# A change to a kernel

A Trainium2 kernel in raw Bass. Each change is traced through the code before it is run; then its result is given, and at the end why.

## The inputs

From the reference program:

~~~python
kernel_name = 'mk_macaron_d1_jaxref_r8_d34b66'
~~~

The reference program's inputs, by name, type and shape:

~~~text
L0_attn_hidden_states: float32 [1, 2048, 512]
L0_attn_Wq: float32 [4096, 512]
L0_attn_Wk: float32 [1024, 512]
L0_attn_Wv: float32 [1024, 512]
L0_attn_Wo: float32 [512, 4096]
L0_attn_Wg: float32 [4096, 512]
L0_attn_Win: float32 [32, 512]
L0_attn_dt_bias: float32 [32]
L0_attn_A_log_bias: float32 [32]
L0_attn_gnorm_w: float32 [128]
L0_ffn_router_weight: float32 [64, 512]
L0_ffn_router_bias: float32 [64]
L0_ffn_expert_bias: float32 [64, 512]
~~~

## The kernel

This version passes the check below. Parts that the changes do not touch are left out, as marked.

~~~python
from contextlib import ExitStack
import numpy as np
import concourse.bass as bass
from concourse import mybir
F32 = mybir.dt.float32
BF16 = mybir.dt.bfloat16
ALU = mybir.AluOpType
ACT = mybir.ActivationFunctionType
AX = mybir.AxisListType
P = 128
HID = 512
KT = HID // P
H, KVH = 32, 8
G = H // KVH
L = 2048
NCH = L // P
BLK = 4
TB = BLK * P
NB = L // TB
NE = 64
TOPK = 8
EPS = 1e-5
FAR = 1.0e30
GW = G * P
NPIECE = 2 + 3 * G
PK, PQ, PV_, PG, PO = 0, 1, 1 + G, 2 + G, 2 + 2 * G
NFILL = 2 + 2 * G
PEEL = 3
FILLS = {0: {"A": 0, "B": 1, "C": 2}, 1: {"A": 3, "B": 4, "C": 5}, 2: {"A": 6, "B": 7}, 3: {"A": 8, "B": 9}}
FILL_BANK = (0, 1, 2, 1, 0, 1, 2, 0, 2, 1)
OUT_BANK = (0, 2, 1, 2)
OUT_BANK_END = {10: 1, 11: 2, 12: 0, 13: 1, 14: 0, 15: 1}
AFTER_FILL = {0: 3, 1: 2, 3: 2, 5: 2, 7: 3, 8: 2}
AFTER_FILL_PEELED = {0: 3, 1: 3, 2: 3, 3: 2, 4: 4, 5: 2, 6: 4, 7: 3}
HI = {9: (0, 1), 10: (2, 3), 11: (4, 5), 12: (6, 7), 13: (8, 9), 17: (10, 11), 18: (12, 13)}
LO_POOL = {n: HI[n][:1] for n in HI}
LO_DVE = {n: HI[n][1:] for n in HI}
LOADS = {3: (0, 1), 9: (2, 3), 10: (4, 5), 11: (6, 7), 12: (8, 9), 13: (10, 11), 17: (12, 13)}
POOL_LO = [i for n in sorted(LO_POOL) for i in LO_POOL[n]]
DVE_LO = [i for n in sorted(LO_DVE) for i in LO_DVE[n]]
def steps(last):
    return range(PEEL, NCH if last else NCH + PEEL)
def weights_at(when, n, last):
    return () if last else when.get(n if n >= PEEL else n + NCH, ())
def filled(n, last):
    return {} if last and n // BLK == NB - 1 else FILLS[n % BLK]
def use_of(b, item):
    return NFILL * b + item
def z_turn(n, last=False):
# ... lines 50 to 55 left out
def out_bank(n, last):
    return OUT_BANK_END[n] if last and n in OUT_BANK_END else OUT_BANK[(n + 2) % BLK]
def cs_event(n):
    return n - (n + 1) // NCH
def in_event(n):
    return n - n // NCH - 1
def build(nc, x, cos, sin, masks, wall, rwt, rb, eb2, wint, dtb, alog, gn, out):
    rows_dram = nc.dram_tensor("rows_dram", (NCH, KVH, GW), F32).ap()
    with ExitStack() as ctx:
        def sb(name, shape, dt=F32):
            return ctx.enter_context(nc.sbuf_tensor(name, shape, dt))
        class Sem:
            def __init__(self, name, per=0, before=0, free=0):
                self.sem = ctx.enter_context(nc.semaphore(name))
                self.per, self.base, self.free = per, before + free, free
            def at(self, g, idx):
                assert self.base + idx >= 0 or (isinstance(g, int) and g * self.per + self.base + idx >= 0), "waits are above zero"
                return g * self.per + (self.base + idx + 1)
        ACC = sb("ACC", [P, NCH, HID])
        XTH = sb("XTH", [P, KT, L], BF16)
        XTL = sb("XTL", [P, KT, L], BF16)
        COS = sb("COS", [P, L])
        SIN = sb("SIN", [P, L])
        WH = sb("WH", [P, NPIECE, HID], BF16)
        WL = sb("WL", [P, NPIECE, HID], BF16)
        STAGE = sb("STAGE", [P, 2, HID])
        EG = sb("EG", [P, NCH * H])
        WJ = sb("WJ", [P, NCH * H])
        DT = sb("DT", [P, NCH * H])
        DCH = sb("DCH", [P, NCH * H])
        NG = sb("NG", [P, NCH * H])
        ROWS = sb("ROWS", [P, 2, GW])
        AFTER = sb("AFTER", [P, P])
        IDF = sb("IDF", [P, P])
        IDB = sb("IDB", [P, P], BF16)
        HALF = sb("HALF", [P, G])
        EPSC = sb("EPSC", [P, G])
        GNH = sb("GNH", [P, 1])
        RWT = sb("RWT", [P, KT, NE])
        RB = sb("RB", [P, NE])
        EBH = sb("EBH", [P, HID], BF16)
        EBL = sb("EBL", [P, HID], BF16)
        BS = sb("BS", [P, 2, BLK, 6])
        MV = sb("MV", [P, 2, BLK, 2])
        VE = sb("VE", [P, 2, BLK])
        RSTD = sb("RSTD", [P, 2, BLK])
        NMR = sb("NMR", [P, 2, BLK])
        BANK = [ctx.enter_context(nc.psum_tensor(f"B{i}", [P, 512], F32)) for i in range(8)]
        RING = (BANK[0], BANK[1], BANK[3])
        B_S, B_PV, B_IN, B_CS, B_T = BANK[2], *BANK[4:8]
        LOGITS, TURNED, MIX, DOTS = BANK[0], BANK[1], BANK[2:6], BANK[6]
        def memory(stack, tensors):
            return [stack.enter_context(nc.sbuf_tensor(name, shape, dt)) for name, shape, dt in tensors]
        with ExitStack() as over:
            MASKS, ONES, DTB, ALOG, SPD, GF, NGT = memory(over, (
                ("MASKS", [P, 3, P], F32), ("ONES", [P, P], F32), ("DTB", [P, H], F32), ("ALOG", [P, H], F32),
                ("SPD", [P, 2, 7, BLK * H], F32), ("GF", [P, NCH * H], F32), ("NGT", [P, NB, P], F32)))
        PF = sb("PF", [P, GW])
        PH = sb("PH", [P, 2, GW], BF16)
        PL = sb("PL", [P, 2, GW], BF16)
        WVF = sb("WVF", [P, G, P])
        WVH = sb("WVH", [P, GW], BF16)
        WVL = sb("WVL", [P, GW], BF16)
        YF = sb("YF", [P, GW])
        SS = sb("SS", [P, G])
        RM = sb("RM", [P, G])
        RR = sb("RR", [P, G])
        ZTH = sb("ZTH", [P, 2, GW], BF16)
        ZTL = sb("ZTL", [P, 2, GW], BF16)
        ST = sb("ST", [P, GW])
        STH = sb("STH", [P, GW], BF16)
        STL = sb("STL", [P, GW], BF16)
        with ExitStack() as over:
            (XN, XNT, LG, MX, MR, NM, EX, SUM, MK, WU, S8, RC, HRC, WS, WN, WHL, WT, WINF, WINH, WINL,
             EBF, GN) = memory(over, (
                ("XN", [P, 2, BLK, HID], F32), ("XNT", [P, BLK, HID], F32),
                ("LG", [P, BLK, NE], F32), ("MX", [P, BLK, TOPK], F32), ("MR", [P, BLK, NE], F32), ("NM", [P, BLK], F32),
                ("EX", [P, BLK, NE], F32), ("SUM", [P, BLK], F32), ("MK", [P, BLK, NE], F32), ("WU", [P, BLK, NE], F32),
                ("S8", [P, BLK], F32), ("RC", [P, BLK], F32), ("HRC", [P, BLK], F32), ("WS", [P, BLK], F32),
                ("WN", [P, BLK, NE], F32), ("WHL", [P, BLK, 2 * NE], BF16), ("WT", [P, BLK, P], BF16),
                ("WINF", [P, KT, H], F32), ("WINH", [P, KT, H], BF16), ("WINL", [P, KT, H], BF16),
                ("EBF", [P, HID], F32), ("GN", [P, 1], F32)))
        QS = sb("QS", [P, 2, TB])
        QF = sb("QF", [P, G, TB])
        QH = sb("QH", [P, 2, G, TB], BF16)
        QL = sb("QL", [P, 2, G, TB], BF16)
        KH = sb("KH", [P, 2, TB], BF16)
        KL = sb("KL", [P, 2, TB], BF16)
        KDH = sb("KDH", [P, 2, TB], BF16)
        KDL = sb("KDL", [P, 2, TB], BF16)
        VF = sb("VF", [P, 2, TB])
        VH = sb("VH", [P, 2, TB], BF16)
        VL = sb("VL", [P, 2, TB], BF16)
        G2 = sb("G2", [P, BLK + 1, GW])
        KF = sb("KF", [P, TB])
        LTF, TRIF = MASKS[:, 0, :], MASKS[:, 1, :]
        ring_full = Sem("ring_full", NB * NFILL)
        ring_free = Sem("ring_free", NB * NFILL)
        out_full = Sem("out_full", NCH, free=2)
        out_free = Sem("out_free", NCH, free=1)
# ... lines 156 to 176 left out
        inter_read = Sem("inter_read", NCH - 1, free=1)
# ... lines 178 to 180 left out
        st_ready = Sem("st_ready", NCH - 1, free=1)
# ... lines 182 to 194 left out
        f_bs, f_xn = ([Sem(f"{n}{w}", 4) for w in range(2)] for n in ("f_bs", "f_xn"))
        f_tp, f_xnt, f_lg, f_mx, f_mr, f_nm, f_ex = (Sem(n, k) for n, k in (
            ("f_tp", 4), ("f_xnt", 4), ("f_lg", 1), ("f_mx", 1), ("f_mr", 1), ("f_nm", 1), ("f_ex", 1)))
        f_gate, f_l = Sem("f_gate", 9), Sem("f_l", 1)
        f_wt, f_wtc, f_mix, f_ax, f_acc = (Sem(n, k) for n, k in (
            ("f_wt", 1), ("f_wtc", 1), ("f_mix", 4), ("f_ax", 4), ("f_acc", 4)))
        f_tp2, f_xth, f_xtl = (Sem(n, 4) for n in ("f_tp2", "f_xth", "f_xtl"))
        d_dot, d_x, d_abs, d_e, d_e2, d_g, d_cum, d_exp, d_wj, d_turned, d_rows = (Sem(n, 1) for n in (
            "d_dot", "d_x", "d_abs", "d_e", "d_e2", "d_g", "d_cum", "d_exp", "d_wj", "d_turned", "d_rows"))
        d_sent, after_ready = Sem("d_sent"), Sem("after_ready")
# ... lines 205 to 224 left out
        def _(sp):
# ... lines 226 to 258 left out
            def step(g, n, last):
                if not (last and n >= NCH - 3):
                    load_rows(g, n + 3)
                for i in weights_at(LOADS, n, last):
                    load_piece(g + 1 if n >= PEEL else g, i, g)
# ... lines 264 to 270 left out
            for k in range(NB - 1):
                sp.wait_ge(f_acc.sem, f_acc.at(NB + k, 3))
                sp.dma_start(out[k], ACC[:, k * BLK:(k + 1) * BLK, :]).then_inc(out_sent.sem, 16)
            for i in range(BLK):
                sp.wait_ge(f_acc.sem, f_acc.at(2 * NB - 1, i))
                sp.dma_start(out[NB - 1][:, i, :], ACC[:, (NB - 1) * BLK + i, :]).then_inc(out_sent.sem, 16)
            sp.wait_ge(out_sent.sem, 16 * (NB - 1 + BLK))
        def chunks_of(f):
            return ACC[:, f % NB * BLK:(f % NB + 1) * BLK, :]
        def dve_stats(dve, w, f, chunks=range(BLK)):
            if w == 0 and f < NB:
                dve.wait_ge(x_landed[f].sem, 16)
            if w == 1:
                dve.wait_ge(f_acc.sem, f_acc.at(f, 3))
            if f:
                dve.wait_ge(f_nmr[w].sem, f_nmr[w].at(f - 1, 0))
            A = chunks_of(f)
            for i in chunks:
                nc.vector.bn_stats(BS[:, w, i, :], A[:, i, :]).then_inc(f_bs[w].sem, 1)
            if BLK - 1 not in chunks:
                return
            dve.wait_ge(f_bs[w].sem, f_bs[w].at(f, BLK - 1))
            for i in range(BLK):
                ins = nc.vector.bn_aggr(MV[:, w, i, :], BS[:, w, i, :])
            ins.then_inc(f_mv[w].sem, 1)
        def pool_rstd(pool, w, f):
            pool.wait_ge(f_mv[w].sem, f_mv[w].at(f, 0))
            if f:
                pool.wait_ge(f_xn[w].sem, f_xn[w].at(f - 1, 3))
            nc.gpsimd.tensor_tensor(VE[:, w, :], MV[:, w, :, 1], EPSC[:, :], ALU.add)
            nc.gpsimd.tensor_scalar(NMR[:, w, :], MV[:, w, :, 0], -1.0, None, ALU.mult).then_inc(f_ve[w].sem, 1)
            pool.wait_ge(f_ve[w].sem, f_ve[w].at(f, 0))
            nc.gpsimd.tensor_tensor(RSTD[:, w, :], VE[:, w, :], HALF[:, 0:BLK], ALU.pow).then_inc(f_rstd[w].sem, 1)
            pool.wait_ge(f_rstd[w].sem, f_rstd[w].at(f, 0))
            nc.gpsimd.tensor_tensor(NMR[:, w, :], NMR[:, w, :], RSTD[:, w, :], ALU.mult).then_inc(f_nmr[w].sem, 1)
        def act_normalise(act, w, f):
            act.wait_ge(f_nmr[w].sem, f_nmr[w].at(f, 0))
            if w == 1:
                act.wait_ge(f_ax.sem, f_ax.at(f, 3))
            elif 2 <= f < NB + 2:
                act.wait_ge(f_tp2.sem, f_tp2.at(min(f - 2, NB - 1), 3))
            elif f >= NB + 2:
                act.wait_ge(f_acc.sem, f_acc.at(f - 2, 3))
            A = chunks_of(f)
            for i in range(BLK):
                nc.scalar.activation(XN[:, f % 2, i, :], A[:, i, :], ACT.Identity, bias=NMR[:, w, i:i + 1],
                                     scale=RSTD[:, w, i:i + 1]).then_inc(f_xn[w].sem, 1)
        def pe_turn(pe, f):
            for i in range(BLK):
                pe.wait_ge(f_xn[0].sem, f_xn[0].at(f, i))
                if 2 <= f < NB:
                    pe.wait_ge(f_xtl.sem, f_xtl.at(f - 2, i))
                elif f >= NB + 2:
                    pe.wait_ge(f_ax.sem, f_ax.at(f - 2, i))
                elif f % NB:
                    pe.wait_ge(f_xnt.sem, f_xnt.at(f - 1, i))
                for k in range(KT):
                    ins = nc.tensor.transpose(MIX[i][:, k * P:(k + 1) * P], XN[:, f % 2, i, k * P:(k + 1) * P], IDF[:, :])
                ins.then_inc(f_tp.sem, 1)
        def act_turned(act, f):
            for i in range(BLK):
                act.wait_ge(f_tp.sem, f_tp.at(f, i))
                nc.scalar.activation(XNT[:, i, :], MIX[i][:, :], ACT.Copy).then_inc(f_xnt.sem, 1)
        def pe_logits(pe, f):
            if f:
                pe.wait_ge(f_l.sem, f_l.at(f - 1, 0))
            for i in range(BLK):
                pe.wait_ge(f_xnt.sem, f_xnt.at(f, i))
                for k in range(KT):
                    ins = nc.tensor.matmul(LOGITS[:, i * NE:(i + 1) * NE], XNT[:, i, k * P:(k + 1) * P], RWT[:, k, :],
                                           start=(k == 0), stop=(k == KT - 1))
            ins.then_inc(f_lg.sem, 1)
        def dve_gate(dve, f):
            dve.wait_ge(f_lg.sem, f_lg.at(f, 0))
            nc.vector.tensor_tensor(LG[:, :, :], LOGITS[:, 0:BLK * NE].rearrange("p (b e) -> p b e", b=BLK),
                                    RB[:, None, :].broadcast_to([P, BLK, NE]), ALU.add).then_inc(f_l.sem, 1)
            dve.wait_ge(f_l.sem, f_l.at(f, 0))
            for i in range(BLK):
                ins = nc.vector.max(MX[:, i, :], LG[:, i, :])
            ins.then_inc(f_mx.sem, 1)
            dve.wait_ge(f_mx.sem, f_mx.at(f, 0))
            nc.vector.tensor_scalar(NM[:, :], MX[:, :, 0], -1.0, None, ALU.mult).then_inc(f_nm.sem, 1)
            for i in range(BLK):
                ins = nc.vector.match_replace(MR[:, i, :], MX[:, i, :], LG[:, i, :], -3.0e38)
            ins.then_inc(f_mr.sem, 1)
            dve.wait_ge(f_mr.sem, f_mr.at(f, 0))
            nc.vector.tensor_tensor(MK[:, :, :], LG[:, :, :], MR[:, :, :], ALU.not_equal).then_inc(f_gate.sem, 1)
            dve.wait_ge(f_gate.sem, f_gate.at(f, 0))
            dve.wait_ge(f_ex.sem, f_ex.at(f, 0))
            nc.vector.tensor_reduce(SUM[:, :], EX[:, :, :], AX.X, ALU.add).then_inc(f_gate.sem, 1)
            nc.vector.tensor_tensor(WU[:, :, :], MK[:, :, :], EX[:, :, :], ALU.mult).then_inc(f_gate.sem, 1)
            dve.wait_ge(f_gate.sem, f_gate.at(f, 1))
            nc.vector.reciprocal(RC[:, :], SUM[:, :]).then_inc(f_gate.sem, 1)
            dve.wait_ge(f_gate.sem, f_gate.at(f, 2))
            nc.vector.tensor_reduce(S8[:, :], WU[:, :, :], AX.X, ALU.add).then_inc(f_gate.sem, 1)
            dve.wait_ge(f_gate.sem, f_gate.at(f, 3))
            nc.vector.tensor_scalar(HRC[:, :], RC[:, :], 0.5, None, ALU.mult).then_inc(f_gate.sem, 1)
            dve.wait_ge(f_gate.sem, f_gate.at(f, 5))
            nc.vector.tensor_tensor(WN[:, :, :], WU[:, :, :], HRC[:, :, None].broadcast_to([P, BLK, NE]), ALU.mult).then_inc(f_gate.sem, 1)
            nc.vector.tensor_tensor(WS[:, :], S8[:, :], HRC[:, :], ALU.mult)
            dve.wait_ge(f_gate.sem, f_gate.at(f, 6))
            nc.vector.tensor_copy(WHL[:, :, 0:NE], WN[:, :, :]).then_inc(f_gate.sem, 1)
            dve.wait_ge(f_gate.sem, f_gate.at(f, 7))
            nc.vector.tensor_tensor(WHL[:, :, NE:2 * NE], WN[:, :, :], WHL[:, :, 0:NE], ALU.subtract).then_inc(f_gate.sem, 1)
        def act_exp(act, f):
            act.wait_ge(f_nm.sem, f_nm.at(f, 0))
            act.wait_ge(f_l.sem, f_l.at(f, 0))
            for i in range(BLK):
                ins = nc.scalar.activation(EX[:, i, :], LG[:, i, :], ACT.Exp, bias=NM[:, i:i + 1])
            ins.then_inc(f_ex.sem, 1)
        def pe_weights(pe, f):
            pe.wait_ge(f_gate.sem, f_gate.at(f, 8))
            WTP = TURNED[:, 0:256].bitcast(BF16)
            for i in range(BLK):
                ins = nc.tensor.transpose(WTP[:, i * P:(i + 1) * P], WHL[:, i, :], IDB[:, :])
            ins.then_inc(f_wt.sem, 1)
        def act_weights(act, f):
            act.wait_ge(f_wt.sem, f_wt.at(f, 0))
            nc.scalar.activation(WT[:, :, :], TURNED[:, 0:256].bitcast(BF16).rearrange("p (b t) -> p b t", b=BLK),
                                 ACT.Copy).then_inc(f_wtc.sem, 1)
        def pe_mix(pe, f):
            pe.wait_ge(f_wtc.sem, f_wtc.at(f, 0))
            for i in range(BLK):
                if (f + 1) % NB:
                    pe.wait_ge(f_xnt.sem, f_xnt.at(f + 1, i))
                nc.tensor.matmul(MIX[i][:, :], WT[:, i, :], EBH[:, :], start=True, stop=False)
                nc.tensor.matmul(MIX[i][:, :], WT[:, i, :], EBL[:, :], start=False, stop=True).then_inc(f_mix.sem, 1)
        def dve_scaled(dve, f):
            A = chunks_of(f)
            dve.wait_ge(f_xn[0].sem, f_xn[0].at(f, 3))
            for i in range(BLK):
                nc.vector.scalar_tensor_tensor(A[:, i, :], XN[:, f % 2, i, :], WS[:, i:i + 1], A[:, i, :],
                                               ALU.mult, ALU.add).then_inc(f_ax.sem, 1)
        def dve_add(dve, f):
            A = chunks_of(f)
            for i in range(BLK):
                dve.wait_ge(f_ax.sem, f_ax.at(f, i))
                dve.wait_ge(f_mix.sem, f_mix.at(f, i))
                nc.vector.tensor_tensor(A[:, i, :], A[:, i, :], MIX[i][:, :], ALU.add).then_inc(f_acc.sem, 1)
        def dve_mixed(dve, f):
            dve.wait_ge(f_xn[0].sem, f_xn[0].at(f, 3))
            for i in range(BLK):
                dve.wait_ge(f_mix.sem, f_mix.at(f, i))
                nc.vector.scalar_tensor_tensor(XN[:, f % 2, i, :], XN[:, f % 2, i, :], WS[:, i:i + 1], MIX[i][:, :],
                                               ALU.mult, ALU.add).then_inc(f_ax.sem, 1)
        def pool_sum(pool, f, i):
            pool.wait_ge(f_ax.sem, f_ax.at(f, i))
            A = chunks_of(f)
            nc.gpsimd.tensor_tensor(A[:, i, :], A[:, i, :], XN[:, f % 2, i, :], ALU.add).then_inc(f_acc.sem, 1)
        def pe_turn2(pe, f):
            for i in range(BLK):
                pe.wait_ge(f_xn[1].sem, f_xn[1].at(f, i))
                pe.wait_ge(f_acc.sem, f_acc.at(f, i))
                for k in range(KT):
                    ins = nc.tensor.transpose(MIX[i][:, k * P:(k + 1) * P], XN[:, f % 2, i, k * P:(k + 1) * P], IDF[:, :])
                ins.then_inc(f_tp2.sem, 1)
        def pe_dt(pe, f):
            for i in range(BLK):
# ... lines 429 to 435 left out
        def act_turned2(act, f):
            for i in range(BLK):
                act.wait_ge(f_tp2.sem, f_tp2.at(f, i))
                nc.scalar.activation(XTH[:, :, f * TB + i * P:f * TB + (i + 1) * P],
                                     MIX[i][:, :].rearrange("p (k t) -> p k t", k=KT), ACT.Copy).then_inc(f_xth.sem, 1)
        def dve_turned2(dve, f):
            for i in range(BLK):
                dve.wait_ge(f_xth.sem, f_xth.at(f, i))
                tok = f * TB + i * P
                nc.vector.tensor_tensor(XTL[:, :, tok:tok + P], MIX[i][:, :].rearrange("p (k t) -> p k t", k=KT),
                                        XTH[:, :, tok:tok + P], ALU.subtract).then_inc(f_xtl.sem, 1)
        BH = BLK * H
        SPX, SPA, SPE, SP2, SPR, SPS, SPY = (SPD[:, :, i, :] for i in range(7))
# ... lines 449 to 510 left out
        def _(pe):
# ... lines 512 to 623 left out
            def turn_z(g, n, last=False):
                pe.wait_ge(turn_free.sem, turn_free.at(g, z_turn(n, last) - 1))
                pe.wait_ge(z_ready.sem, z_ready.at(g, n))
                for h in range(G):
                    ins = nc.tensor.transpose(B_T[:, h * P:(h + 1) * P], YF[:, h * P:(h + 1) * P], IDF[:, :])
                ins.then_inc(zt_full.sem, 1)
            def project_out(g, n, last=False):
                step_n = n + 2
                into = RING[out_bank(n, last)]
                if last and step_n // BLK >= NB - 1:
                    pe.wait_ge(ring_free.sem, ring_free.at(g, use_of(NB - 1, NFILL - 1)))
                    pe.wait_ge(out_free.sem, out_free.at(g, n - 2))
                else:
                    b = step_n // BLK
                    before = {0: use_of(b + 1, PK), 1: use_of(b + 1, PQ + 1), 2: use_of(b + 1, PV_), 3: use_of(b + 1, PG + 2)}[step_n % BLK]
                    pe.wait_ge(ring_free.sem, ring_free.at(g, before))
                pe.wait_ge(zth_ready.sem, zth_ready.at(g, n))
                pe.wait_ge(turn_free.sem, turn_free.at(g, z_turn(n, last)))
                for h in range(G):
                    if n % NCH == 0:
                        pe.wait_ge(wh_ready.sem, wh_ready.at(g, n // NCH * NPIECE + PO + h))
                        signal, k = wl_of(PO + h)
                        pe.wait_ge(signal.sem, signal.at(g, n // NCH * signal.per + k))
                    c = slice(h * P, (h + 1) * P)
                    ins = mm3(into[:, :], ZTH[:, n % 2, c], ZTL[:, n % 2, c], WH[:, PO + h, :], WL[:, PO + h, :], h == 0, h == G - 1)
                ins.then_inc(out_full.sem, 1)
# ... lines 650 to 658 left out
            def step(g, n, last):
                b, s = divmod(n, BLK)
                def slot(x):
                    if x in filled(n, last):
                        fill(g, b + 1, filled(n, last)[x], n, b == NB - 1, g + 1)
                if not (last and n == NCH - 1):
                    scores(g, n + 1)
                slot("A")
                read_state(g, n)
                if n:
                    turn_z(g, n - 1, last)
                attend(g, n)
                if s == 1 and n >= 2:
                    project_out(g, n - 2, last)
                slot("B")
                slot("C")
                if s == 2 and filled(n, last):
                    turn_keys(g, b + 1)
                if s != 1 and n >= 2:
                    project_out(g, n - 2, last)
            for n in range(PEEL):
                step(0, n, False)
            with pe.Fori(0, KVH - 1) as g:
                for n in steps(False):
                    step(g, n, False)
            for n in steps(True):
                step(KVH - 1, n, True)
            turn_z(KVH - 1, NCH - 1, True)
            project_out(KVH - 1, NCH - 2, True)
            pe_turn(pe, NB)
            project_out(KVH - 1, NCH - 1, True)
            pe.wait_ge(out_free.sem, out_free.at(KVH - 1, NCH - 2))
            pe_logits(pe, NB)
            for f in range(NB, 2 * NB):
                if f + 1 < 2 * NB:
                    pe_turn(pe, f + 1)
                if f == NB:
                    pe.wait_ge(out_free.sem, out_free.at(KVH - 1, NCH - 1))
                pe_weights(pe, f)
                pe_mix(pe, f)
                if f + 1 < 2 * NB:
                    pe_logits(pe, f + 1)
        @block.scalar
        def _(act):
            for signal in (decay_ready, ph_ready, qh_ready, ss_ready, sth_ready, wvh_ready):
                act.sem_inc(signal.sem, signal.free)
            act.wait_ge(c_landed.sem, 16 * 9)
            nc.scalar.activation(EBH[:, :], EBF[:, :], ACT.Copy).then_inc(const_act.sem, 1)
            nc.scalar.activation(WINH[:, :, :], WINF[:, :, :], ACT.Copy).then_inc(const_act.sem, 1)
            nc.scalar.activation(ALOG[:, :], ALOG[:, :], ACT.Exp).then_inc(a_ready.sem, 1)
            def split_hi(g, i):
                act.wait_ge(w_landed[i % 2].sem, g * (NPIECE // 2 * 16) + (i // 2 + 1) * 16)
                nc.scalar.activation(WH[:, i, :], STAGE[:, i % 2, :], ACT.Copy).then_inc(wh_ready.sem, 1)
# ... lines 712 to 742 left out
            def keys_hi(g, b):
                act.wait_ge(kt_full.sem, kt_full.at(g, b))
                act.wait_ge(cs_full.sem, cs_full.at(g, cs_event(4 * (b - 1) - 1)))
                nc.scalar.activation(KDH[:, b % 2, :], B_T[:, :], ACT.Copy).then_inc(kdh_ready.sem, 1)
# ... lines 747 to 825 left out
            def step(g, n, last):
# ... lines 827 to 830 left out
                def slot(x):
                    item = now[x]
                    if item < PV_:
                        swap(g, b + 1, item, use_of(b + 1, item))
                    elif item == PV_:
                        values(g, b + 1, use_of(b + 1, item))
                    else:
                        gate(g, b + 1, item - PG, use_of(b + 1, item))
                def next_weights():
                    for i in weights_at(HI, n, last):
                        if n >= PEEL:
                            last_use(g, n, i)
                        split_hi(g + 1 if n >= PEEL else g, i)
                if nxt:
                    p_hi(g, n + 1)
                if s == 1 and now:
                    hi(g, b + 1, back["B"])
# ... lines 848 to 878 left out
                    slot("C")
                if s == 2 and now:
                    keys_hi(g, b + 1)
            for n in range(PEEL):
                step(0, n, False)
            with act.Fori(0, KVH - 1) as g:
                for n in steps(False):
                    step(g, n, False)
            for n in steps(True):
                step(KVH - 1, n, True)
            act_normalise(act, 0, NB)
            zt_hi(KVH - 1, NCH - 1)
            act_turned(act, NB)
            act_normalise(act, 0, NB + 1)
            for f in range(NB, 2 * NB):
                act_exp(act, f)
                if NB + 1 < f + 1 < 2 * NB:
                    act_normalise(act, 0, f + 1)
                if f + 1 < 2 * NB:
                    act_turned(act, f + 1)
                act_weights(act, f)
        @block.gpsimd
        def _(pool):
            for signal in (pl_ready, ql_ready, wvf_ready, wvl_ready, rm_ready):
                pool.sem_inc(signal.sem, signal.free)
            nc.gpsimd.memset(HALF[:, :], -0.5).then_inc(const_pool.sem, 1)
            nc.gpsimd.memset(EPSC[:, :], EPS).then_inc(const_pool.sem, 1)
            pool.wait_ge(const_pool.sem, 2)
            def split_lo(g, i):
# ... lines 908 to 975 left out
            def step(g, n, last):
                b, s = divmod(n, BLK)
                now = filled(n, last)
                nxt = not (last and n == NCH - 1)
                def sine(x):
                    times_sin(g, b + 1, now[x])
                def next_lo():
                    for i in weights_at(LO_POOL, n, last):
                        split_lo(g + 1 if n >= PEEL else g, i)
                if nxt:
                    p_lo(g, n + 1)
                    weighted_v(g, n + 1)
                if s == 1 and now:
                    lo(g, b + 1, FILLS[0]["A"])
                if s == 2 and now:
                    lo(g, b + 1, FILLS[1]["A"])
                    lo(g, b + 1, FILLS[1]["B"])
                if s < 2 and now:
                    sine("A")
                if n % NCH == 2:
                    next_lo()
                if not (last and n >= NCH - 2):
                    mask_rows(g, n + 2)
                inv_rms(g, n)
                if s == 0 and now:
                    sine("B")
                if nxt:
                    wv_lo(g, n + 1)
                if s == 1 and now:
                    sine("B")
                if s == 0 and now:
                    sine("C")
                if n % NCH != 2:
                    next_lo()
            for n in range(PEEL):
                step(0, n, False)
            with pool.Fori(0, KVH - 1) as g:
                for n in steps(False):
                    step(g, n, False)
            for n in steps(True):
                step(KVH - 1, n, True)
            pool_rstd(pool, 0, NB)
            pool_rstd(pool, 0, NB + 1)
            for f in range(NB, 2 * NB):
                if f + 2 < 2 * NB:
                    pool_rstd(pool, 0, f + 2)
                for i in range(BLK if f + 1 < 2 * NB else 0):
                    pool_sum(pool, f, i)
        @block.vector
        def _(dve):
# ... lines 1026 to 1145 left out
            def add_out(g, n, last=False):
                dve.wait_ge(out_full.sem, out_full.at(g, n))
                nc.vector.tensor_tensor(ACC[:, n % NCH, :], ACC[:, n % NCH, :], RING[out_bank(n, last)][:, :], ALU.add).then_inc(out_free.sem, 1)
# ... lines 1149 to 1163 left out
            def step(g, n, last):
# ... lines 1165 to 1169 left out
                def slot(x):
                    if now[x] < PV_:
                        times_cos(g, b + 1, now[x], use(now[x]))
                    else:
                        silu2(g, b + 1, now[x] - PG, use(now[x]))
                def next_lo():
                    for i in weights_at(LO_DVE, n, last):
                        w_lo(g + 1 if n >= PEEL else g, i)
                def add(item):
                    add_sin(g, b + 1, item, use(item))
# ... lines 1180 to 1201 left out
                if s < 2 and now:
                    add(now["A"])
                state_lo(g, n)
                if last and n >= NCH - BLK:
                    dve_stats(dve, 0, NB, (n - NCH + BLK,))
                gated(g, n)
                if s == 1 and n >= PEEL:
                    add_out(g, n - 2, last)
# ... lines 1210 to 1222 left out
                    step(g, n, False)
            for n in steps(True):
                step(KVH - 1, n, True)
            add_out(KVH - 1, NCH - 3, True)
            zt_lo(KVH - 1, NCH - 1)
            add_out(KVH - 1, NCH - 2, True)
            dve_stats(dve, 0, NB + 1)
            add_out(KVH - 1, NCH - 1, True)
            for f in range(NB, 2 * NB):
                dve_gate(dve, f)
                if f + 2 < 2 * NB:
                    dve_stats(dve, 0, f + 2)
                if f + 1 < 2 * NB:
                    dve_mixed(dve, f)
            dve_scaled(dve, 2 * NB - 1)
            dve.wait_ge(f_acc.sem, f_acc.at(2 * NB - 2, 3))
            dve_add(dve, 2 * NB - 1)
def constants():
    f = np.float32
    inv = f(1.0) / np.power(f(10000.0), np.arange(0, P, 2, dtype=f) / f(P), dtype=f)
# ... lines 1243 to 1248 left out
def kernel(**inputs):
# ... lines 1250 to 1273 left out
    aps = [nc.dram_tensor(k, v.shape, mybir.dt.from_np(v.dtype), kind="ExternalInput").ap() for k, v in arrays.items()]
    o = nc.dram_tensor("out", (NB, P, BLK, HID), F32, kind="ExternalOutput").ap()
# ... lines 1276 to 1279 left out
~~~

## The check

Each version is built for the chip and then run in the instruction-level simulator with its race detector on. The run must end, and the outputs must be finite and agree with the reference within bounds. A version can fail by a data race, a semaphore race, a deadlock, NaN or inf, wrong values, a read of memory that it has not written, or a refusal by the build. The simulator fills memory that was never written with NaN and refuses most reads of bytes that still belong to an earlier tile.

## Change 1, to the kernel above

~~~diff
--- before.py
+++ after.py
@@ -29,7 +29,7 @@
 FILLS = {0: {"A": 0, "B": 1, "C": 2}, 1: {"A": 3, "B": 4, "C": 5}, 2: {"A": 6, "B": 7}, 3: {"A": 8, "B": 9}}
 FILL_BANK = (0, 1, 2, 1, 0, 1, 2, 0, 2, 1)
 OUT_BANK = (0, 2, 1, 2)
-OUT_BANK_END = {10: 1, 11: 2, 12: 0, 13: 1, 14: 0, 15: 1}
+OUT_BANK_END = {10: 1, 11: 2, 12: 1, 13: 2, 14: 1, 15: 1}
 AFTER_FILL = {0: 3, 1: 2, 3: 2, 5: 2, 7: 3, 8: 2}
 AFTER_FILL_PEELED = {0: 3, 1: 3, 2: 3, 3: 2, 4: 4, 5: 2, 6: 4, 7: 3}
 HI = {9: (0, 1), 10: (2, 3), 11: (4, 5), 12: (6, 7), 13: (8, 9), 17: (10, 11), 18: (12, 13)}
@@ -72,6 +72,9 @@
                 assert self.base + idx >= 0 or (isinstance(g, int) and g * self.per + self.base + idx >= 0), "waits are above zero"
                 return g * self.per + (self.base + idx + 1)
         ACC = sb("ACC", [P, NCH, HID])
+        with ExitStack() as over:
+            TXN = over.enter_context(nc.sbuf_tensor("TXN", [P, 3, BLK, HID], F32))
+            TXNT = over.enter_context(nc.sbuf_tensor("TXNT", [P, BLK, HID], F32))
         XTH = sb("XTH", [P, KT, L], BF16)
         XTL = sb("XTL", [P, KT, L], BF16)
         COS = sb("COS", [P, L])
@@ -103,7 +106,15 @@
         BANK = [ctx.enter_context(nc.psum_tensor(f"B{i}", [P, 512], F32)) for i in range(8)]
         RING = (BANK[0], BANK[1], BANK[3])
         B_S, B_PV, B_IN, B_CS, B_T = BANK[2], *BANK[4:8]
-        LOGITS, TURNED, MIX, DOTS = BANK[0], BANK[1], BANK[2:6], BANK[6]
+        LOGITS, DOTS = BANK[0], BANK[6]
+        def turned(f):
+            return BANK[1] if f < NB else BANK[3]
+        def mix(f, i):
+            return BANK[2 + i] if f < NB else BANK[(2, 6, 4, 5)[i]]
+        def xn(f, i):
+            return XN[:, f % 2, i, :] if f < NB else TXN[:, (f - NB) % 3, i, :]
+        def xnt(f, i):
+            return XNT[:, i, :] if f < NB else TXNT[:, i, :]
         def memory(stack, tensors):
             return [stack.enter_context(nc.sbuf_tensor(name, shape, dt)) for name, shape, dt in tensors]
         with ExitStack() as over:
@@ -131,7 +142,7 @@
                 ("XN", [P, 2, BLK, HID], F32), ("XNT", [P, BLK, HID], F32),
                 ("LG", [P, BLK, NE], F32), ("MX", [P, BLK, TOPK], F32), ("MR", [P, BLK, NE], F32), ("NM", [P, BLK], F32),
                 ("EX", [P, BLK, NE], F32), ("SUM", [P, BLK], F32), ("MK", [P, BLK, NE], F32), ("WU", [P, BLK, NE], F32),
-                ("S8", [P, BLK], F32), ("RC", [P, BLK], F32), ("HRC", [P, BLK], F32), ("WS", [P, BLK], F32),
+                ("S8", [P, BLK], F32), ("RC", [P, BLK], F32), ("HRC", [P, BLK], F32), ("WS", [P, 2, BLK], F32),
                 ("WN", [P, BLK, NE], F32), ("WHL", [P, BLK, 2 * NE], BF16), ("WT", [P, BLK, P], BF16),
                 ("WINF", [P, KT, H], F32), ("WINH", [P, KT, H], BF16), ("WINL", [P, KT, H], BF16),
                 ("EBF", [P, HID], F32), ("GN", [P, 1], F32)))
@@ -198,6 +209,7 @@
         f_gate, f_l = Sem("f_gate", 9), Sem("f_l", 1)
         f_wt, f_wtc, f_mix, f_ax, f_acc = (Sem(n, k) for n, k in (
             ("f_wt", 1), ("f_wtc", 1), ("f_mix", 4), ("f_ax", 4), ("f_acc", 4)))
+        f_end = Sem("f_end", 4)
         f_tp2, f_xth, f_xtl = (Sem(n, 4) for n in ("f_tp2", "f_xth", "f_xtl"))
         d_dot, d_x, d_abs, d_e, d_e2, d_g, d_cum, d_exp, d_wj, d_turned, d_rows = (Sem(n, 1) for n in (
             "d_dot", "d_x", "d_abs", "d_e", "d_e2", "d_g", "d_cum", "d_exp", "d_wj", "d_turned", "d_rows"))
@@ -272,7 +284,10 @@
                 sp.wait_ge(f_acc.sem, f_acc.at(NB + k, 3))
                 sp.dma_start(out[k], ACC[:, k * BLK:(k + 1) * BLK, :]).then_inc(out_sent.sem, 16)
             for i in range(BLK):
-                sp.wait_ge(f_acc.sem, f_acc.at(2 * NB - 1, i))
+                if i < 2:
+                    sp.wait_ge(f_acc.sem, f_acc.at(2 * NB - 1, i))
+                else:
+                    sp.wait_ge(f_end.sem, f_end.at(0, i - 2))
                 sp.dma_start(out[NB - 1][:, i, :], ACC[:, (NB - 1) * BLK + i, :]).then_inc(out_sent.sem, 16)
             sp.wait_ge(out_sent.sem, 16 * (NB - 1 + BLK))
         def chunks_of(f):
@@ -286,6 +301,8 @@
                 dve.wait_ge(f_nmr[w].sem, f_nmr[w].at(f - 1, 0))
             A = chunks_of(f)
             for i in chunks:
+                if f >= NB:
+                    dve.wait_ge(out_free.sem, out_free.at(KVH - 1, (f - NB) * BLK + i))
                 nc.vector.bn_stats(BS[:, w, i, :], A[:, i, :]).then_inc(f_bs[w].sem, 1)
             if BLK - 1 not in chunks:
                 return
@@ -303,43 +320,53 @@
             nc.gpsimd.tensor_tensor(RSTD[:, w, :], VE[:, w, :], HALF[:, 0:BLK], ALU.pow).then_inc(f_rstd[w].sem, 1)
             pool.wait_ge(f_rstd[w].sem, f_rstd[w].at(f, 0))
             nc.gpsimd.tensor_tensor(NMR[:, w, :], NMR[:, w, :], RSTD[:, w, :], ALU.mult).then_inc(f_nmr[w].sem, 1)
-        def act_normalise(act, w, f):
+        def act_normalise(act, w, f, chunks=range(BLK)):
             act.wait_ge(f_nmr[w].sem, f_nmr[w].at(f, 0))
             if w == 1:
                 act.wait_ge(f_ax.sem, f_ax.at(f, 3))
-            elif 2 <= f < NB + 2:
-                act.wait_ge(f_tp2.sem, f_tp2.at(min(f - 2, NB - 1), 3))
-            elif f >= NB + 2:
-                act.wait_ge(f_acc.sem, f_acc.at(f - 2, 3))
+            elif 2 <= f < NB:
+                act.wait_ge(f_tp2.sem, f_tp2.at(f - 2, 3))
+            elif f >= NB + 3:
+                act.wait_ge(f_acc.sem, f_acc.at(f - 3, 3))
+            elif f >= NB:
+                act.wait_ge(ring_full.sem, ring_full.at(KVH - 1, use_of(NB - 1, NFILL - 1)))
             A = chunks_of(f)
-            for i in range(BLK):
-                nc.scalar.activation(XN[:, f % 2, i, :], A[:, i, :], ACT.Identity, bias=NMR[:, w, i:i + 1],
+            for i in chunks:
+                nc.scalar.activation(xn(f, i), A[:, i, :], ACT.Identity, bias=NMR[:, w, i:i + 1],
                                      scale=RSTD[:, w, i:i + 1]).then_inc(f_xn[w].sem, 1)
-        def pe_turn(pe, f):
-            for i in range(BLK):
+        def pe_turn(pe, f, chunks=range(BLK)):
+            for i in chunks:
                 pe.wait_ge(f_xn[0].sem, f_xn[0].at(f, i))
                 if 2 <= f < NB:
                     pe.wait_ge(f_xtl.sem, f_xtl.at(f - 2, i))
+                elif f == 1:
+                    pe.wait_ge(f_xnt.sem, f_xnt.at(0, i))
+                elif f == NB and i:
+                    pe.wait_ge(f_xnt.sem, f_xnt.at(NB, i - 1))
                 elif f >= NB + 2:
                     pe.wait_ge(f_ax.sem, f_ax.at(f - 2, i))
-                elif f % NB:
-                    pe.wait_ge(f_xnt.sem, f_xnt.at(f - 1, i))
+                into = BANK[0] if f == NB else mix(f, i)
                 for k in range(KT):
-                    ins = nc.tensor.transpose(MIX[i][:, k * P:(k + 1) * P], XN[:, f % 2, i, k * P:(k + 1) * P], IDF[:, :])
+                    ins = nc.tensor.transpose(into[:, k * P:(k + 1) * P], xn(f, i)[:, k * P:(k + 1) * P], IDF[:, :])
                 ins.then_inc(f_tp.sem, 1)
-        def act_turned(act, f):
-            for i in range(BLK):
+        def act_turned(act, f, chunks=range(BLK)):
+            for i in chunks:
                 act.wait_ge(f_tp.sem, f_tp.at(f, i))
-                nc.scalar.activation(XNT[:, i, :], MIX[i][:, :], ACT.Copy).then_inc(f_xnt.sem, 1)
-        def pe_logits(pe, f):
-            if f:
+                if f > NB:
+                    act.wait_ge(f_lg.sem, f_lg.at(f - 1, 0))
+                nc.scalar.activation(xnt(f, i), (BANK[0] if f == NB else mix(f, i))[:, :], ACT.Copy).then_inc(f_xnt.sem, 1)
+        def pe_logits(pe, f, chunks=range(BLK)):
+            if f == NB:
+                pe.wait_ge(f_xnt.sem, f_xnt.at(NB, BLK - 1))
+            elif f:
                 pe.wait_ge(f_l.sem, f_l.at(f - 1, 0))
-            for i in range(BLK):
+            for i in chunks:
                 pe.wait_ge(f_xnt.sem, f_xnt.at(f, i))
                 for k in range(KT):
-                    ins = nc.tensor.matmul(LOGITS[:, i * NE:(i + 1) * NE], XNT[:, i, k * P:(k + 1) * P], RWT[:, k, :],
+                    ins = nc.tensor.matmul(LOGITS[:, i * NE:(i + 1) * NE], xnt(f, i)[:, k * P:(k + 1) * P], RWT[:, k, :],
                                            start=(k == 0), stop=(k == KT - 1))
-            ins.then_inc(f_lg.sem, 1)
+            if BLK - 1 in chunks:
+                ins.then_inc(f_lg.sem, 1)
         def dve_gate(dve, f):
             dve.wait_ge(f_lg.sem, f_lg.at(f, 0))
             nc.vector.tensor_tensor(LG[:, :, :], LOGITS[:, 0:BLK * NE].rearrange("p (b e) -> p b e", b=BLK),
@@ -367,8 +394,10 @@
             nc.vector.tensor_scalar(HRC[:, :], RC[:, :], 0.5, None, ALU.mult).then_inc(f_gate.sem, 1)
             dve.wait_ge(f_gate.sem, f_gate.at(f, 5))
             nc.vector.tensor_tensor(WN[:, :, :], WU[:, :, :], HRC[:, :, None].broadcast_to([P, BLK, NE]), ALU.mult).then_inc(f_gate.sem, 1)
-            nc.vector.tensor_tensor(WS[:, :], S8[:, :], HRC[:, :], ALU.mult)
+            nc.vector.tensor_tensor(WS[:, f % 2, :], S8[:, :], HRC[:, :], ALU.mult)
             dve.wait_ge(f_gate.sem, f_gate.at(f, 6))
+            if f:
+                dve.wait_ge(f_wt.sem, f_wt.at(f - 1, 0))
             nc.vector.tensor_copy(WHL[:, :, 0:NE], WN[:, :, :]).then_inc(f_gate.sem, 1)
             dve.wait_ge(f_gate.sem, f_gate.at(f, 7))
             nc.vector.tensor_tensor(WHL[:, :, NE:2 * NE], WN[:, :, :], WHL[:, :, 0:NE], ALU.subtract).then_inc(f_gate.sem, 1)
@@ -380,49 +409,60 @@
             ins.then_inc(f_ex.sem, 1)
         def pe_weights(pe, f):
             pe.wait_ge(f_gate.sem, f_gate.at(f, 8))
-            WTP = TURNED[:, 0:256].bitcast(BF16)
+            WTP = turned(f)[:, 0:256].bitcast(BF16)
             for i in range(BLK):
                 ins = nc.tensor.transpose(WTP[:, i * P:(i + 1) * P], WHL[:, i, :], IDB[:, :])
             ins.then_inc(f_wt.sem, 1)
         def act_weights(act, f):
             act.wait_ge(f_wt.sem, f_wt.at(f, 0))
-            nc.scalar.activation(WT[:, :, :], TURNED[:, 0:256].bitcast(BF16).rearrange("p (b t) -> p b t", b=BLK),
+            nc.scalar.activation(WT[:, :, :], turned(f)[:, 0:256].bitcast(BF16).rearrange("p (b t) -> p b t", b=BLK),
                                  ACT.Copy).then_inc(f_wtc.sem, 1)
         def pe_mix(pe, f):
             pe.wait_ge(f_wtc.sem, f_wtc.at(f, 0))
             for i in range(BLK):
                 if (f + 1) % NB:
                     pe.wait_ge(f_xnt.sem, f_xnt.at(f + 1, i))
-                nc.tensor.matmul(MIX[i][:, :], WT[:, i, :], EBH[:, :], start=True, stop=False)
-                nc.tensor.matmul(MIX[i][:, :], WT[:, i, :], EBL[:, :], start=False, stop=True).then_inc(f_mix.sem, 1)
-        def dve_scaled(dve, f):
-            A = chunks_of(f)
-            dve.wait_ge(f_xn[0].sem, f_xn[0].at(f, 3))
-            for i in range(BLK):
-                nc.vector.scalar_tensor_tensor(A[:, i, :], XN[:, f % 2, i, :], WS[:, i:i + 1], A[:, i, :],
-                                               ALU.mult, ALU.add).then_inc(f_ax.sem, 1)
+                if f == 2 * NB - 1:
+                    pe.wait_ge(f_ax.sem, f_ax.at(f - 1, i))
+                nc.tensor.matmul(mix(f, i)[:, :], WT[:, i, :], EBH[:, :], start=True, stop=False)
+                nc.tensor.matmul(mix(f, i)[:, :], WT[:, i, :], EBL[:, :], start=False, stop=True).then_inc(f_mix.sem, 1)
         def dve_add(dve, f):
             A = chunks_of(f)
             for i in range(BLK):
                 dve.wait_ge(f_ax.sem, f_ax.at(f, i))
                 dve.wait_ge(f_mix.sem, f_mix.at(f, i))
-                nc.vector.tensor_tensor(A[:, i, :], A[:, i, :], MIX[i][:, :], ALU.add).then_inc(f_acc.sem, 1)
-        def dve_mixed(dve, f):
+                nc.vector.tensor_tensor(A[:, i, :], A[:, i, :], mix(f, i)[:, :], ALU.add).then_inc(f_acc.sem, 1)
+        def dve_scaled(dve, f):
+            A = chunks_of(f)
             dve.wait_ge(f_xn[0].sem, f_xn[0].at(f, 3))
             for i in range(BLK):
+                nc.vector.scalar_tensor_tensor(A[:, i, :], xn(f, i), WS[:, f % 2, i:i + 1], A[:, i, :],
+                                               ALU.mult, ALU.add).then_inc(f_ax.sem, 1)
+        def dve_mixed(dve, f, chunks=range(BLK)):
+            dve.wait_ge(f_xn[0].sem, f_xn[0].at(f, 3))
+            for i in chunks:
                 dve.wait_ge(f_mix.sem, f_mix.at(f, i))
-                nc.vector.scalar_tensor_tensor(XN[:, f % 2, i, :], XN[:, f % 2, i, :], WS[:, i:i + 1], MIX[i][:, :],
+                nc.vector.scalar_tensor_tensor(xn(f, i), xn(f, i), WS[:, f % 2, i:i + 1], mix(f, i)[:, :],
                                                ALU.mult, ALU.add).then_inc(f_ax.sem, 1)
         def pool_sum(pool, f, i):
             pool.wait_ge(f_ax.sem, f_ax.at(f, i))
             A = chunks_of(f)
-            nc.gpsimd.tensor_tensor(A[:, i, :], A[:, i, :], XN[:, f % 2, i, :], ALU.add).then_inc(f_acc.sem, 1)
+            nc.gpsimd.tensor_tensor(A[:, i, :], A[:, i, :], xn(f, i), ALU.add).then_inc(f_acc.sem, 1)
+        def dve_last(dve, f, chunks):
+            A = chunks_of(f)
+            for i in chunks:
+                nc.vector.scalar_tensor_tensor(A[:, i, :], xn(f, i), WS[:, f % 2, i:i + 1], A[:, i, :],
+                                               ALU.mult, ALU.add).then_inc(f_ax.sem, 1)
+            for i in chunks:
+                dve.wait_ge(f_ax.sem, f_ax.at(f, i))
+                dve.wait_ge(f_mix.sem, f_mix.at(f, i))
+                nc.vector.tensor_tensor(A[:, i, :], A[:, i, :], mix(f, i)[:, :], ALU.add).then_inc(f_end.sem, 1)
         def pe_turn2(pe, f):
             for i in range(BLK):
                 pe.wait_ge(f_xn[1].sem, f_xn[1].at(f, i))
                 pe.wait_ge(f_acc.sem, f_acc.at(f, i))
                 for k in range(KT):
-                    ins = nc.tensor.transpose(MIX[i][:, k * P:(k + 1) * P], XN[:, f % 2, i, k * P:(k + 1) * P], IDF[:, :])
+                    ins = nc.tensor.transpose(mix(f, i)[:, k * P:(k + 1) * P], XN[:, f % 2, i, k * P:(k + 1) * P], IDF[:, :])
                 ins.then_inc(f_tp2.sem, 1)
         def pe_dt(pe, f):
             for i in range(BLK):
@@ -437,12 +477,12 @@
             for i in range(BLK):
                 act.wait_ge(f_tp2.sem, f_tp2.at(f, i))
                 nc.scalar.activation(XTH[:, :, f * TB + i * P:f * TB + (i + 1) * P],
-                                     MIX[i][:, :].rearrange("p (k t) -> p k t", k=KT), ACT.Copy).then_inc(f_xth.sem, 1)
+                                     mix(f, i)[:, :].rearrange("p (k t) -> p k t", k=KT), ACT.Copy).then_inc(f_xth.sem, 1)
         def dve_turned2(dve, f):
             for i in range(BLK):
                 dve.wait_ge(f_xth.sem, f_xth.at(f, i))
                 tok = f * TB + i * P
-                nc.vector.tensor_tensor(XTL[:, :, tok:tok + P], MIX[i][:, :].rearrange("p (k t) -> p k t", k=KT),
+                nc.vector.tensor_tensor(XTL[:, :, tok:tok + P], mix(f, i)[:, :].rearrange("p (k t) -> p k t", k=KT),
                                         XTH[:, :, tok:tok + P], ALU.subtract).then_inc(f_xtl.sem, 1)
         BH = BLK * H
         SPX, SPA, SPE, SP2, SPR, SPS, SPY = (SPD[:, :, i, :] for i in range(7))
@@ -632,7 +672,7 @@
                 into = RING[out_bank(n, last)]
                 if last and step_n // BLK >= NB - 1:
                     pe.wait_ge(ring_free.sem, ring_free.at(g, use_of(NB - 1, NFILL - 1)))
-                    pe.wait_ge(out_free.sem, out_free.at(g, n - 2))
+                    pe.wait_ge(out_free.sem, out_free.at(g, n - (1 if n == NCH - 1 else 2)))
                 else:
                     b = step_n // BLK
                     before = {0: use_of(b + 1, PK), 1: use_of(b + 1, PQ + 1), 2: use_of(b + 1, PV_), 3: use_of(b + 1, PG + 2)}[step_n % BLK]
@@ -664,7 +704,13 @@
                 if not (last and n == NCH - 1):
                     scores(g, n + 1)
                 slot("A")
+                if last and n == NCH - 3:
+                    pe_turn(pe, NB, (0,))
                 read_state(g, n)
+                if last and n in (NCH - 3, NCH - 2):
+                    pe_turn(pe, NB, (n - NCH + 4,))
+                if last and n == NCH - 1:
+                    pe_logits(pe, NB, (0,))
                 if n:
                     turn_z(g, n - 1, last)
                 attend(g, n)
@@ -676,6 +722,10 @@
                     turn_keys(g, b + 1)
                 if s != 1 and n >= 2:
                     project_out(g, n - 2, last)
+                if last and n == NCH - 2:
+                    pe_turn(pe, NB, (3,))
+                if last and n == NCH - 1:
+                    pe_logits(pe, NB, (1, 2, 3))
             for n in range(PEEL):
                 step(0, n, False)
             with pe.Fori(0, KVH - 1) as g:
@@ -685,19 +735,19 @@
                 step(KVH - 1, n, True)
             turn_z(KVH - 1, NCH - 1, True)
             project_out(KVH - 1, NCH - 2, True)
-            pe_turn(pe, NB)
-            project_out(KVH - 1, NCH - 1, True)
-            pe.wait_ge(out_free.sem, out_free.at(KVH - 1, NCH - 2))
-            pe_logits(pe, NB)
             for f in range(NB, 2 * NB):
                 if f + 1 < 2 * NB:
+                    if f == NB:
+                        pe.wait_ge(st_ready.sem, st_ready.at(KVH - 1, cs_event(NCH - 2)))
+                        pe.wait_ge(inter_read.sem, inter_read.at(KVH - 1, in_event(NCH - 1)))
                     pe_turn(pe, f + 1)
+                    pe_logits(pe, f + 1)
                 if f == NB:
-                    pe.wait_ge(out_free.sem, out_free.at(KVH - 1, NCH - 1))
+                    pe.wait_ge(out_free.sem, out_free.at(KVH - 1, NCH - 3))
                 pe_weights(pe, f)
                 pe_mix(pe, f)
-                if f + 1 < 2 * NB:
-                    pe_logits(pe, f + 1)
+                if f == NB:
+                    project_out(KVH - 1, NCH - 1, True)
         @block.scalar
         def _(act):
             for signal in (decay_ready, ph_ready, qh_ready, ss_ready, sth_ready, wvh_ready):
@@ -841,6 +891,13 @@
                         if n >= PEEL:
                             last_use(g, n, i)
                         split_hi(g + 1 if n >= PEEL else g, i)
+                if last and n == NCH - 4:
+                    act_normalise(act, 0, NB, (0, 1, 2))
+                if last and n == NCH - 3:
+                    act_turned(act, NB, (0,))
+                    act_normalise(act, 0, NB, (3,))
+                if last and n in (NCH - 3, NCH - 2):
+                    act_turned(act, NB, (n - NCH + 4,))
                 if nxt:
                     p_hi(g, n + 1)
                 if s == 1 and now:
@@ -879,6 +936,8 @@
                     slot("C")
                 if s == 2 and now:
                     keys_hi(g, b + 1)
+                if last and n == NCH - 2:
+                    act_turned(act, NB, (3,))
             for n in range(PEEL):
                 step(0, n, False)
             with act.Fori(0, KVH - 1) as g:
@@ -886,17 +945,15 @@
                     step(g, n, False)
             for n in steps(True):
                 step(KVH - 1, n, True)
-            act_normalise(act, 0, NB)
+            act_normalise(act, 0, NB + 1)
             zt_hi(KVH - 1, NCH - 1)
-            act_turned(act, NB)
-            act_normalise(act, 0, NB + 1)
             for f in range(NB, 2 * NB):
-                act_exp(act, f)
-                if NB + 1 < f + 1 < 2 * NB:
-                    act_normalise(act, 0, f + 1)
                 if f + 1 < 2 * NB:
                     act_turned(act, f + 1)
+                act_exp(act, f)
                 act_weights(act, f)
+                if f + 2 < 2 * NB:
+                    act_normalise(act, 0, f + 2)
         @block.gpsimd
         def _(pool):
             for signal in (pl_ready, ql_ready, wvf_ready, wvl_ready, rm_ready):
@@ -1007,6 +1064,10 @@
                     sine("C")
                 if n % NCH != 2:
                     next_lo()
+                if last and n == 2 * BLK + 2:
+                    pool_rstd(pool, 0, NB)
+                if last and n == NCH - 2:
+                    pool_rstd(pool, 0, NB + 1)
             for n in range(PEEL):
                 step(0, n, False)
             with pool.Fori(0, KVH - 1) as g:
@@ -1014,12 +1075,10 @@
                     step(g, n, False)
             for n in steps(True):
                 step(KVH - 1, n, True)
-            pool_rstd(pool, 0, NB)
-            pool_rstd(pool, 0, NB + 1)
             for f in range(NB, 2 * NB):
                 if f + 2 < 2 * NB:
                     pool_rstd(pool, 0, f + 2)
-                for i in range(BLK if f + 1 < 2 * NB else 0):
+                for i in range(BLK if f + 1 < 2 * NB else 2):
                     pool_sum(pool, f, i)
         @block.vector
         def _(dve):
@@ -1202,8 +1261,12 @@
                 if s < 2 and now:
                     add(now["A"])
                 state_lo(g, n)
-                if last and n >= NCH - BLK:
-                    dve_stats(dve, 0, NB, (n - NCH + BLK,))
+                if last and BLK + 2 <= n < 2 * BLK + 2:
+                    dve_stats(dve, 0, NB, (n - BLK - 2,))
+                if last and 2 * BLK + 2 <= n < 3 * BLK + 2:
+                    dve_stats(dve, 0, NB + 1, (n - 2 * BLK - 2,))
+                if last and n == NCH - 1:
+                    add_out(g, NCH - 3, True)
                 gated(g, n)
                 if s == 1 and n >= PEEL:
                     add_out(g, n - 2, last)
@@ -1223,20 +1286,21 @@
                     step(g, n, False)
             for n in steps(True):
                 step(KVH - 1, n, True)
-            add_out(KVH - 1, NCH - 3, True)
+            dve_stats(dve, 0, NB + 2, (0, 1))
+            dve_gate(dve, NB)
             zt_lo(KVH - 1, NCH - 1)
             add_out(KVH - 1, NCH - 2, True)
-            dve_stats(dve, 0, NB + 1)
+            dve_stats(dve, 0, NB + 2, (2, 3))
+            dve_mixed(dve, NB)
+            dve_gate(dve, NB + 1)
             add_out(KVH - 1, NCH - 1, True)
-            for f in range(NB, 2 * NB):
-                dve_gate(dve, f)
-                if f + 2 < 2 * NB:
-                    dve_stats(dve, 0, f + 2)
-                if f + 1 < 2 * NB:
-                    dve_mixed(dve, f)
-            dve_scaled(dve, 2 * NB - 1)
-            dve.wait_ge(f_acc.sem, f_acc.at(2 * NB - 2, 3))
-            dve_add(dve, 2 * NB - 1)
+            dve_stats(dve, 0, NB + 3)
+            dve_mixed(dve, NB + 1)
+            dve_gate(dve, NB + 2)
+            dve_gate(dve, NB + 3)
+            dve_mixed(dve, NB + 2)
+            dve_mixed(dve, NB + 3, (0, 1))
+            dve_last(dve, NB + 3, (2, 3))
 def constants():
     f = np.float32
     inv = f(1.0) / np.power(f(10000.0), np.arange(0, P, 2, dtype=f) / f(P), dtype=f)
~~~

### Trace

1. The hunks, in order.
- `OUT_BANK_END`: RING indices for the last head's outputs 12, 13 and 14 change.
- `TXN` (P x 3 x 4 x 512 fp32) and `TXNT` are allocated and released ahead of `XTH`/`XTL`.
- `MIX`/`TURNED` become `mix`, `turned`; `xn`, `xnt` added. For f >= 4 the mix banks are 2, 6, 4, 5 and turned is bank 3.
- `WS` gets two slots. `f_end` is new, and the last two stores wait on it.
- `dve_stats` waits `out_free`. Normalise, turn, logits take chunk lists and new waits.
- `dve_gate` waits `f_wt` of f-1. `pe_mix` waits `f_ax` for f = 7. `dve_last` is new.
- `project_out` for n = 15 waits out 14.
- The steps of all compute engines take in the work of f = 4, and the tails are reordered.

2. Size of the overlay. `TXN` is 3*4*512*4 = 24576 bytes and `TXNT` is 8192, in all 32768. `XTH` and `XTL` are 4*2048*2 = 16384 each, also 32768. The overlay ends exactly where `COS` begins, so no constant lies under it.

3. Does a late fill still read `XTH` when ACT writes `TXN`? The last fills, items 8 and 9, are issued at n = 11, because `filled` returns {} for block 3 of the last head. ACT writes at n = 12 after `ring_full.at(KVH - 1, use_of(NB - 1, NFILL - 1))`, which is 7*40+39 plus one, the final fill. TensorE completes matmuls in program order, as the Trainium skill says on its TensorE page, so every earlier fill has read too. `fill` is left out; its increment is taken from the counts. Closed.

4. Slots of `TXN`: f = 4, 5, 6, 7 use 0, 1, 2, 0. The reuse waits `f_acc.at(4, 3)`, made by `pool_sum(4)`, the last reader. `TXNT` has one slot: `act_turned(f)` waits `f_lg.at(f - 1, 0)`, after which the logits matmuls have read it.

5. Ring banks at the end, RING = (0, 1, 3). Outs 10..15 go to banks 1, 3, 1, 3, 1, 1. Out 10 waits out 8 (bank 1); out 11 waits out 9 (bank 3); 12 waits 10; 13 waits 11; 14 waits 12. Out 15 shares bank 1 with 14, and the changed line makes it wait out 14. Bank 0's last fill is item 7 at step 10; PE waits `ring_free` of item 9 in step 12 before the transpose into bank 0 at step 13. Each next transpose there waits `f_xnt.at(NB, i - 1)`, and the logits of f = 4 wait chunk 3. Bank 0 is ordered.

6. Banks 2, 6, 4, 5 at `pe_turn(5)`. Bank 5: `inter_read.at(7, in_event(15))`, event 14 of 0..14, the last. Bank 6: `st_ready.at(7, cs_event(14))`, again event 14. Bank 4 is read by the combination before z(15), and `turn_z(15)` waited `z_ready`. Bank 2's reader precedes the P operand that `attend(15)` uses. The bodies of `combine` and `attend` are left out; the order rests on those data dependences. Bank 3: `pe_weights(4)` waits `out_free.at(7, 13)`, its last ring user.

7. Do the tail banks keep turn and mix apart? `pe_mix(f)` waits `f_xnt.at(f + 1, i)`, ACT's read of that bank. `pe_turn(6)` waits `f_ax.at(4, i)`, DVE's read of mix(4, i); f = 7 likewise on 5. `pe_mix(7)` has no turn(8), and its added wait on `f_ax.at(6, i)` covers bank mix(6, i). Bank 3 is rewritten only after `f_wtc` of the previous f.

8. Statistics. DVE runs f = 4 at n = 6..9 and f = 5 at n = 10..13. Chunk 3 of f = 4 needs out 3, long done; f = 5 needs outs 4..7. The first f = 5 chunk, at DVE step 10, waits `f_nmr.at(4, 0)`, which Pool gives only at the end of its step 10. Is that a cycle? Pool before it runs `inv_rms(10)` and `wv_lo(11)`. `gated(10)` follows the stats on DVE and consumes `inv_rms(10)`, so everything up to that is independent of `gated`. `wv_lo(11)` needs ACT's high half of weighted V and the end of attend(10), neither of which needs z(10): PE turns z(9) in step 10. ACT gates for chunks 12, 13 use `G2` slots 0, 1 last used by 8, 9. No cycle is visible. `pool_rstd(5)` at step 14 waits DVE step 13 and ACT's chunk 3 at step 13.

9. ACT and PE in steps 13 to 15. ACT starts step 13 with `act_turned(4, (0,))`; PE issues that turn after scores(14), needing bank 2 freed in step 12. Chunk 1 comes after `read_state(13)`, needing state 12, split by step 12 since `state_lo(g, n)` carries argument n. Chunk 3 is normalised before ACT waits for chunk 1. Step 14 repeats this with chunk 2, then 3 at its end on both. PE's logits at step 15 wait chunk 3, done by ACT at the end of 14. `scores`, `read_state` and ACT's step are partly left out.

10. `add_out(13)` before `gated(15)`: PE issues out 13 in step 15 after `turn_z(14)` and attend(15), neither needing z(15). No cycle.

11. The tail by hand. DVE gate(4) needs exp(4), which ACT issues after zt_hi(15) and turned(5); PE turns 5 after out 14, which needs out_free 12 from step 15. Then PE logits(5) needs `f_l(4)`, given first in the gate. Weights(4), mix(4), out 15 follow, the last needing zt_lo(15) and add_out(14), both after gate(4). DVE mixed(4), gate(5), add_out(15), stats(7) proceed; Pool's rstd(7) then needs f_xn(6), which ACT gives after weights(4). ACT norm(7) needs sums(4) and rstd(7). Gate(6), gate(7), mixed(6): gate(7) waits `f_wt(6)`, and PE weights(6) needs only gate(6). PE mix(7) waits mixed(6), which DVE reaches without mix(7). It ends.

12. `WS`: gate(6) writes slot 0 after mixed(4), gate(7) slot 1 after mixed(5); mixed(6) and mixed(7) read separate slots. Each write is ahead of the `WHL` copy whose `f_gate` index 7 DVE waits, covering the read after write. `WHL` is rewritten now before mixed(6), and the added `f_wt` wait orders that against the transposes. `EX` and `NM`: gate waited `f_ex`, and exp(7) waits `f_nm(7)`, behind gate(6)'s reads.

13. The last block. `f_ax` for f = 7 gets two increments from mixed and two from `dve_last`; `pool_sum` covers chunks 0, 1, giving `f_acc.at(7, 0..1)`; chunks 2, 3 come through `f_end` at 1 and 2. `dve_last` waits its own `f_ax` before adding the bank. ACT's read of those `ACC` chunks precedes `f_xn(7, 3)`, waited in mixed. Pool touches no PSUM; each DVE operation has at most one PSUM input. Values equal A + xn*WS + mix in each path.

14. Names `MIX` and `TURNED` vanish; every printed use is rewritten, and uses in left-out lines cannot be checked.

15. Weighing: no fault was found. The riskiest access is ACT's early write of `TXN` over `XTH`, closed by the `ring_full` wait on the last fill. The remaining doubt is a hidden cycle around DVE step 10 or ACT step 13. The forecast is a pass.

Verdict before the run: it passes the check (chance of passing: 86 in 100).

### Result

The version passed the check. It also gave the right result on a Trainium2 chip.

## Why change 1 passed

A near version failed with a data race:

~~~text
RaceCondition: Single-core race (core 0)
READ(ACC) without proper synchronization with prior op WRITE(ACC) which is DVE instruction #3061, but this READ is only synchronized with DVE instructions through #3059.
Prior Instruction I-11032 : DVE TensorTensor wait:S[out_full]>=130 out=[dt.float32@ACC_set+7680:[[8192, 128], [1, 512]]] in=[dt.float32@ACC_set+7680:[[8192, 128], [1, 512]], dt.float32@B1_set:[[512, 128], [1, 512]]] op=AluOpType.add  update:S[out_free]++1
Current Instruction I-11037 : DVE BNStats out=[dt.float32@BS_set+18:[[48, 128], [1, 6]]] in=[dt.float32@ACC_set+7680:[[8192, 128], [1, 512]]]  update:S[f_bs0]++1
~~~

From that version to this one:

~~~diff
--- before.py
+++ after.py
@@ -302,4 +302,6 @@
             A = chunks_of(f)
             for i in chunks:
+                if f >= NB:
+                    dve.wait_ge(out_free.sem, out_free.at(KVH - 1, (f - NB) * BLK + i))
                 nc.vector.bn_stats(BS[:, w, i, :], A[:, i, :]).then_inc(f_bs[w].sem, 1)
             if BLK - 1 not in chunks:
@@ -421,4 +423,6 @@
                 if (f + 1) % NB:
                     pe.wait_ge(f_xnt.sem, f_xnt.at(f + 1, i))
+                if f == 2 * NB - 1:
+                    pe.wait_ge(f_ax.sem, f_ax.at(f - 1, i))
                 nc.tensor.matmul(mix(f, i)[:, :], WT[:, i, :], EBH[:, :], start=True, stop=False)
                 nc.tensor.matmul(mix(f, i)[:, :], WT[:, i, :], EBL[:, :], start=False, stop=True).then_inc(f_mix.sem, 1)
~~~

The easiest break is a Vector read after a Vector write in the new tail: `add_out(KVH - 1, NCH - 1, True)` is followed directly by `dve_stats(dve, 0, NB + 3)`. The near run names this pair. The add waits `S[out_full]>=130`, which is 7*16+2+15+1, so it is output 15, written at `ACC_set+7680` = 15*512. The `BNStats` writes `BS_set+18` = 3*6, chunk 3 of f = 7, and reads those same elements. It was synchronised with DVE only through #3059, while the write is #3061. Queue order on one engine was not enough.

The added `dve.wait_ge(out_free.sem, out_free.at(KVH - 1, (f - NB) * BLK + i))` waits for 7*16+1+15+1 = 129, the increment of that very add. The deciding rule comes from the message. The Trainium skill's VectorE page agrees that program order and DRAIN do not make a same-engine read after write safe. Its measured staleness vanished with one intervening Vector operation, and three `bn_stats` stand between here, so harm on a chip from this pair is not shown.

The tail is otherwise held by `ring_full` on the last fill before `TXN` covers `XTH`, and by waits such as those on `f_xnt`, `f_ax` and `out_free` before banks are rewritten.

The trace in hindsight. The forecast was right. The decision rested on steps 3 to 7 and 10 to 13, which close the overlay, banks and tail order. The real near miss was not traced: step 1 lists that `dve_stats` waits `out_free`, and step 8 speaks of outs 3 and 4..7 only, never of output 15 against chunk 3 of f = 7. Step 11 passes that spot as "add_out(15), stats(7) proceed", a liveness check. Steps 6, 8 and 9 rested partly on left-out lines, step 8 on a guess about the `G2` slots. The pass settles the doubts about a hidden cycle at DVE step 10 and ACT step 13, and the left-out uses of `MIX` and `TURNED`.

To carry over. When a tail reorder puts a Vector statistics read shortly after the Vector add that writes the same chunk, find a wait or an explicit drain that covers that add, for the last chunk too. For such a Vector pair, queue order and operations in between do not satisfy the race detector.
